# A change to a kernel

A Trainium2 kernel in Tile for eight cores. Each change is traced through the code before it is run; then its result is given, and at the end why.

## The inputs

From the reference program:

~~~python
kernel_name = 'mk_macaron_d1_jaxref_r8_5de910'
_drawn_inputs = setup_float32
def setup_float32(seed: int=0):
    np.random.seed(seed)
    _w = jnp.asarray
    def _L0_attn_setup():
        import jax, jax.numpy as jnp
        import numpy as np
        BATCH, SEQ, D_MODEL, STATE_DIM = (8, 256, 128, 128)
        def _cayley_circulant_eigenvalues(a_params, n):
            half_n = n // 2
            a_full = jnp.zeros((n,), dtype=a_params.dtype)
            a_full = a_full.at[1:half_n].set(a_params[:half_n - 1])
            a_full = a_full.at[half_n + 1:].set(-a_params[:half_n - 1][::-1])
            omega = jnp.fft.fft(a_full).imag
            w2 = omega * omega
            denom = 1.0 + w2
            return ((1.0 - w2) / denom + 1j * (-2.0 * omega / denom)).astype(jnp.complex64)
        key = jax.random.key(0)
        k1, k2, k3, k4 = jax.random.split(key, 4)
        u = jax.random.normal(k1, (BATCH, SEQ, D_MODEL), dtype=jnp.float32)
        a_params = jax.random.normal(k2, (STATE_DIM // 2,), dtype=jnp.float32) * 0.1
        B_w = jax.random.normal(k3, (STATE_DIM, D_MODEL), dtype=jnp.float32) / np.sqrt(D_MODEL).astype(np.float32)
        C_w = jax.random.normal(k4, (D_MODEL, STATE_DIM), dtype=jnp.float32) / np.sqrt(STATE_DIM).astype(np.float32)
        D = jnp.zeros((D_MODEL,), dtype=jnp.float32)
        return {'u': u, 'a_params': a_params, 'B_w': B_w, 'C_w': C_w, 'D': D}
    _L0_attn_in = _L0_attn_setup()
    def _L0_ffn_setup():
        import jax, jax.numpy as jnp
        import numpy as np
        B, S, D = (4, 256, 128)
        E = 8
        F = 512
        T = B * S
        CAP = 160
        key = jax.random.key(0)
        k1, k2, k3, k4 = jax.random.split(key, 4)
        inputs = jax.random.normal(k1, (B, S, D), dtype=jnp.float32)
        gate_w = jax.random.normal(k2, (D, E), dtype=jnp.float32) / np.sqrt(D)
        w1 = jax.random.normal(k3, (E, D, F), dtype=jnp.float32) / np.sqrt(D)
        w2 = jax.random.normal(k4, (E, F, D), dtype=jnp.float32) / np.sqrt(F)
        return {'inputs': inputs, 'gate_w': gate_w, 'w1': w1, 'w2': w2}
    _L0_ffn_in = _L0_ffn_setup()
    _d = {'L0_attn_u': _L0_attn_in['u'], 'L0_attn_a_params': _L0_attn_in['a_params'], 'L0_attn_B_w': _L0_attn_in['B_w'], 'L0_attn_C_w': _L0_attn_in['C_w'], 'L0_attn_D': _L0_attn_in['D'], 'L0_ffn_gate_w': _L0_ffn_in['gate_w'], 'L0_ffn_w1': _L0_ffn_in['w1'], 'L0_ffn_w2': _L0_ffn_in['w2']}
    _x0 = _d['L0_attn_u']
    _d['L0_attn_u'] = jax.random.normal(jax.random.fold_in(jax.random.key(0), 1), (8, 512, 128), dtype=_x0.dtype)
    del _x0
    return _d
def setup_float32(seed=0):
    import zlib
    import numpy as np
    out = dict(_drawn_inputs(seed))
    spreads = {'L0_attn_D': (0.0, 0.8)}
    factors = {}
    for name, (base, spread) in spreads.items():
        noise = np.random.default_rng([zlib.crc32(name.encode()), seed]).standard_normal(out[name].shape)
        drawn = base * np.exp(spread * noise) if base else spread * noise
        out[name] = jnp.asarray(drawn.astype(out[name].dtype))
    for name, factor in factors.items():
        out[name] = (out[name] * factor).astype(out[name].dtype)
    return out
def setup_inputs():
    return {k: jnp.asarray(v).astype(jnp.bfloat16) for k, v in setup_float32(0).items()}
~~~

## The kernel

This version passes the check below. Parts that the changes do not touch are left out, as marked.

~~~python
from contextlib import ExitStack
import ml_dtypes
import numpy as np
import concourse.bass as bass
from concourse import mybir
BF = mybir.dt.bfloat16
F32 = mybir.dt.float32
F16 = mybir.dt.float16
ALU = mybir.AluOpType
AF = mybir.ActivationFunctionType
AX = mybir.AxisListType
CAP = 160
NE = 8
STEP = CAP + 1
def input_shard_spec():
    m = ("core_a", "core_b", "hbm")
    return {
        "L0_attn_u": (m, None, None),
        "L0_ffn_w1": (m, None, None),
        "L0_ffn_w2": (m, None, None),
    }
def _consts():
# ... lines 23 to 27 left out
    slot = np.repeat(np.arange(1, CAP + 1), 2)[None, :].repeat(128, 0)
# ... lines 29 to 46 left out
    ssin = np.zeros((128, 128))
    nn = np.arange(1, 64)[:, None]
    s = -2.0 * np.sin(2 * np.pi * ((nn * k) % 128) / 128)
    ssin[0:63, :] = np.concatenate([s, s], 1)
# ... lines 51 to 55 left out
    w8 = np.tile(8.0 - np.arange(8), 4)[None, :].repeat(128, 0)
# ... lines 57 to 62 left out
    b16 = lambda *x: np.concatenate(x, 1).astype(ml_dtypes.bfloat16)
    bf = np.ascontiguousarray(np.concatenate([b16(a2m, slot), fa, b16(a2, tri, swap)], 1)).view(np.float32)
    fq = np.concatenate([q1, q2, p1, p2], 1).astype(np.float32)
    return bf, fq
class K:
    pass
class Bank:
    def __init__(self):
        self.tile = None
        self.left = 0
        self.use = {}
    def f32(self):
        return self.tile[:]
    def bf(self):
        return self.tile[:].bitcast(BF)
ORDER = """
41P 1P 42A 2V 40G 43P 0A 3V 44V 45P 6V 4V 46P 48P 47P 49V 7P 50V 8V 57P 51V 9V 52V 10V 53G 5V 54V 79G 11V 12V
59A 55V 71G 81P 107V 14V 13V 73G 99V 60A 15V 77G 100P 101V 58A 75G 61A 17V 64V 62A 16V 102P 82A 80S 103V 131A
104P 105V 124V 18V 56G 122V 128V 70G 72S 20V 63A 136G 134A 126V 106P 19V 125P 130A 74S 108V 123P 139G 21V 135P
129P 109V 140P 137G 65V 23V 22V 78S 132A 138P 25G 127P 133P 141P 88A 110P 90G 142A 24A 111V 76S 121V 89A 143P
27G 116V 145P 144A 149P 120V 147P 146A 118V 92P 150P 26G 29G 28A 91A 117V 30G 148P 31G 152A 66A 112V 114V 151A
119V 154G 113V 93A 95P 115V 153G 67V 94P 32A 33G 68V 97P 96V 34G 155P 177P 69V 35G 98A 156V 157V 36A 37G 38G
178V 158V 39G 161P 86A 83A 179V 201P 180V 202V 84P 162A 159A 183P 163P 184V 225P 160A 203V 181A 164A 207P 85V
204V 165V 185P 166P 182A 170P 205A 171P 208V 186A 87V 226V 209P 187V 231P 167A 206A 189P 227V 188P 232V 190V
228V 210A 191V 233P 168A 211V 229A 169V 213P 194P 212P 214V 230A 218P 192A 195P 215A 172P 219P 216A 173A 234V
237P 238A 193V 217V 235A 236P 240P 244P 196P 239V 220P 175P 174G 245P 176V 241P 197A 199P 221A 246P 223P 248P
242P 198G 200V 249P 247A 251P 224V 250P 252V 253V 254V 255V 222G 243V 260P 263A 265A 276P 257V 261P 268V 264A
262A 258V 269V 266A 256G 278V 267A 275G 259G 279P 280V 286V 281P 283P 270V 282V 271A 309A 303V 315G 285P 318G
305V 301V 316G 310A 304P 306P 302P 313A 319P 311A 277A 314P 307V 287V 272V 284V 273V 288V 308P 312P 317P 274V
320P 321A 289P 290A 295V 322P 323A 324P 298V 326P 328P 325A 327P 329P 300V 294V 331V 330A 299V 292V 291V 296V
293A 332G 333G 297V 334P 337P 335V 340P 338V 343P 336G 341V 344V 339G 342G 345G
"""
class Plan:
    HOP = 0.19
    SAME = {"V": 0.13, "A": 0.14, "G": 0.1, "P": 0.0, "S": 0.0}
    def __init__(self, avail):
        self.ops = []
        self.avail = dict(avail)
        self.writers, self.readers = {}, {}
    def op(self, eng, dur, fn, r=(), w=(), acc=(), lat=0.0, boost=0.0, own=0.0, also=()):
        o = K()
        o.also, o.own = dict(also), own
        o.eng, o.fn, o.lat, o.boost = eng, fn, lat, boost
        o.dur = dur if isinstance(dur, dict) else {e: dur for e in eng}
        o.i = len(self.ops)
        o.deps, o.at = set(), 0.0
        for t in tuple(r):
            assert t in self.writers or t in self.avail, t
            o.deps |= set(self.writers.get(t, ()))
            o.at = max(o.at, self.avail.get(t, 0.0))
        for t in w:
            o.deps |= set(self.writers.get(t, ())) | set(self.readers.get(t, ()))
        for t in r:
            self.readers.setdefault(t, []).append(o.i)
        for t in w:
            self.writers.setdefault(t, []).append(o.i)
        for t in acc:
            self.writers.setdefault(t, []).append(o.i)
        o.banks = [t for t in {*r, *w, *acc} if isinstance(t, Bank)]
        for b in o.banks:
            b.left += 1
        self.ops.append(o)
    def run(self, t0, tiles, filler):
        ops = self.ops
        n = len(ops)
        free = {e: t0 for e in "VAGPS"}
        banks = [(t0, t) for t in tiles]
        done, where = {}, {}
        last_pe = t0
        order = [(int(x[:-1]), x[-1]) for x in ORDER.split()]
        assert sorted(i for i, _ in order) == list(range(n))
        for i, e in order:
            o = ops[i]
            t = max(free[e], o.at)
            for b in o.banks:
                if b.tile is None:
                    banks.sort(key=lambda q: q[0])
                    at, b.tile = banks.pop(0)
                    t = max(t, at + self.HOP)
            for d in o.deps:
                t = max(t, done[d] + (self.SAME[e] if where[d] == e and not ops[d].lat else self.HOP))
            for b in o.banks:
                t = max([t] + [x + self.HOP for k, x in b.use.items() if k != e])
            dur = o.dur[e] * (1.45 if e == "P" and t < 8.2 else 1)
            if e == "P":
                filler(t - last_pe, t)
                last_pe = t + dur
            o.fn(e)
            free[e] = t + dur
            done[i] = t + dur + o.lat
            for x, d in o.also.items():
                free[x] += d
            where[i] = e
            for b in o.banks:
                b.use[e] = t + dur
                b.left -= 1
                if not b.left:
                    banks.append((t + dur, b.tile))
def kernel(tc, ins, outs):
    nc = tc.nc
    V, A, G, PE = nc.vector, nc.scalar, nc.gpsimd, nc.tensor
# ... lines 164 to 167 left out
    with ExitStack() as es:
        pool = es.enter_context(tc.sbuf_pool(name="sb", bufs=1))
        pp = es.enter_context(tc.psum_pool(name="ps", bufs=1))
        def T(shape, dt, name):
            return pool.tile(shape, dt, name=name)
        bank_tiles = [pp.tile([128, 512], F32, name=f"bank{k}") for k in range(8)]
        pfill = bank_tiles.pop()
        B = {}
# ... lines 176 to 184 left out
        fin = [T([128, 8, 256], BF, f"fin{h}") for h in range(2)]
        cc = es.enter_context(
            tc.collective(
                replica_groups=[list(range(8))],
                shared_outs=[t[:] for t in B.values()] + [t[:] for t in fin],
                sems=14,
            )
# ... lines 192 to 200 left out
        NA = 128 + 2 * CAP
        NB = NA + 2 * 298
        dum = T([128, 512], BF, "dum")
# ... lines 204 to 208 left out
        G.affine_select(out=ident, in_=ident, compare_op=ALU.not_equal, fill=1.0, base=0, pattern=[[-1, 128]],
                        channel_multiplier=1)
# ... lines 211 to 219 left out
        w2 = T([128, 4, 128], BF, "w2")
# ... lines 221 to 225 left out
        slot = cb[:, 128:NA].rearrange("p (s b) -> p s b", b=2)
        slot1 = slot[:, :, 0]
# ... lines 228 to 234 left out
        ones = T([128, 128], BF, "ones")
# ... lines 236 to 238 left out
        one = T([128, 1], F32, "one")
# ... lines 240 to 242 left out
        E = T([128, 2, 130], F32, "E")
# ... lines 244 to 249 left out
        def fill(n, w=256):
            for _ in range(n):
                PE.matmul(pfill[:, 0:w], lhsT=dum[:, 0:128], rhs=dum[:, 0:w], start=True, stop=True)
        R = Plan({"x0": 2.62, "cb1": 2.0, "gate": 2.7, "fa": 3.5, "ap": 3.5, "cb2": 3.5, "w1r": 4.0, "cb3": 4.4, "const": 0.5})
        E_ = {"V": V, "A": A, "G": G, "P": PE}
        def v(dur, fn, r=(), w=(), boost=0.0):
            R.op("V", dur, lambda e: fn(), r, w, boost=boost)
        def a(dur, fn, r=(), w=(), boost=0.0):
            R.op("A", dur, lambda e: fn(), r, w, boost=boost)
        def g(dur, fn, r=(), w=(), lat=0.0):
            R.op("G", dur, lambda e: fn(), r, w, lat=lat)
        def p(dur, fn, r=(), w=(), acc=(), boost=0.0):
            R.op("P", dur, lambda e: fn(), r, w, acc, boost=boost)
        def copy(da, dv_, out_, src, r, w, boost=0.0):
            R.op("AV", {"A": da, "V": dv_},
                 lambda e: A.copy(out_, src()) if e == "A" else V.tensor_copy(out_, src()), r, w, boost=boost)
        def mm(o, l, r, start=True, stop=True):
            PE.matmul(o, lhsT=l, rhs=r, start=start, stop=stop)
        def send(dur_lat, sem, dst, src, r, w, pat="R p f -> S p R f", **kw):
            def fn():
                inc = cc.remote_dma_broadcast_einops(dst, src, remote_sem=cc.sems[sem], repeat=pat, **kw)
                cc.wait_inc(cc.sems[sem], inc, acquire=[dst])
            R.op("G", 0.12, lambda e: fn(), r, w, lat=dur_lat, own=30.0)
# ... lines 273 to 282 left out
        v(0.07, lambda: V.tensor_copy(prefb[:], ptt[:, 8:16]), ["ptt"], ["prefb"])
        def late(name, key, dst, src, lat=2.3, own=1.0):
            R.op("G", 0.05, lambda e: G.memset(key, 0.0), ["me0"], ["g" + name], own=own)
            R.op("S", 0.42, lambda e: nc.sync.dma_start(out=dst, in_=src), ["g" + name], [name], lat=lat, own=own)
# ... lines 287 to 330 left out
        def route(M):
# ... lines 332 to 334 left out
                def lg(c=c):
                    o = M.pl.f32()[:, 8 * c:8 * c + 8]
                    mm(o, M.tok(c), ghi[:], True, False)
                    mm(o, M.tok(c), glo[:], False, True)
# ... lines 339 to 350 left out
            v(0.1, lambda: V.tensor_tensor(mask[:], w8, bc8(me[:]), op=ALU.is_equal), [f"me{s}"], [f"mask{s}"])
            def count():
                with nc.allow_low_precision("small exact counts"):
                    V.tensor_reduce(cnt[:], mask[:].rearrange("p c e -> p e c"), axis=AX.X, op=ALU.add)
# ... lines 355 to 358 left out
            def pvf():
                for c in range(4):
                    mm(pv.f32()[:, 128 * c:128 * c + 128], M.fin_tok(c), cen)
# ... lines 362 to 365 left out
                def pwf():
                    for c in range(4):
                        o = pw.f32()[:, 8 * c:8 * c + 8]
                        mm(o, M.fin_tok(c), ghi[:], True, False)
                        mm(o, M.fin_tok(c), glo[:], False, True)
# ... lines 371 to 374 left out
            for c in range(4):
                a(0.28, lambda c=c: A.activation(sq[:], pv.f32()[:, 128 * c:128 * c + 128], AF.Square,
                                                 accum_out=var[:, c:c + 1]), [pv], [f"var{s}{c}"])
            a(0.19, lambda: A.activation(rs[:], var[:], AF.Ln, scale=1.0 / 128, bias=eps[:]),
              [f"var{s}{c}" for c in range(4)], [f"lnv{s}"])
            a(0.1, lambda: A.activation(rs[:], rs[:], AF.Exp, scale=-0.5), [f"lnv{s}"], [f"rs{s}"])
            lw = lambda: pw.f32()[:, 0:32].rearrange("p (c e) -> p c e", c=4)
            mxw, mk = mx, f"mx{s}"
            if M.fresh:
                mxw, mk = T([128, 4], F32, f"mxw{s}"), f"mxw{s}"
                v(0.1, lambda: V.tensor_reduce(mxw[:], lw(), axis=AX.X, op=ALU.max), [pw], [mk])
            dl = T([128, 4, 8], F32, f"dl{s}")
            w = M.w = T([128, 4], F32, f"w{s}")
            v(0.1, lambda: V.tensor_tensor(dl[:], lw(), bc8(mxw[:]), op=ALU.subtract), [pw, mk], [f"dl{s}"])
            v(0.1, lambda: V.tensor_tensor(dl[:], dl[:], bc8(rs[:]), op=ALU.mult), [f"dl{s}", f"rs{s}"], [f"dm{s}"])
            a(0.12, lambda: A.activation(dl[:], dl[:], AF.Exp), [f"dm{s}"], [f"de{s}"])
            v(0.1, lambda: V.tensor_reduce(w[:], dl[:], axis=AX.X, op=ALU.add), [f"de{s}"], [f"w1{s}"])
            v(0.08, lambda: V.reciprocal(w[:], w[:]), [f"w1{s}"], [f"w2{s}"])
            v(0.08, lambda: V.scalar_tensor_tensor(w[:], w[:], 0.5, rs[:], op0=ALU.mult, op1=ALU.mult),
              [f"w2{s}", f"rs{s}"], [f"w{s}"])
        def expert(M, sizes, na, ng):
            s = M.s
            m = T([128, 32], BF, f"mem{s}")
            cs = T([128, 32], BF, f"cs{s}")
            sl = T([128, 16, 2], BF, f"sl{s}")
            pz = Bank()
            v(0.14, lambda: V.tensor_scalar(m[:], B["m", s][:].rearrange("p r c -> p (r c)"), eid8, None,
                                            op0=ALU.is_equal), [f"mall{s}", "ptt"], [f"m{s}"])
            p(0.03, lambda: mm(pz.f32()[:, 0:32], a2m, m[:], True, False), [f"m{s}", "cb2"], [pz])
            v(0.12, lambda: V.tensor_tensor_scan(cs[:], m[:], zero32[:], 0.0, op0=ALU.add, op1=ALU.add),
              [f"m{s}"], [f"cs{s}"])
            p(0.03, lambda: mm(pz.f32()[:, 0:32], ones[:], cs[:], False, True), [f"cs{s}"], [pz])
            v(0.1, lambda: V.tensor_scalar(sl[:].rearrange("p a b -> p (a b)"), pz.f32()[:, 0:32], -8192.0, None,
                                           op0=ALU.add), [pz], [f"sl{s}"])
            pf = Bank()
            full = T([1, 1], mybir.dt.int32, f"full{s}")
            p(0.03, lambda: mm(pf.f32()[0:1, 0:1], cs[:, 15:16], ones[:, 0:1]), [f"cs{s}"], [pf])
            v(0.08, lambda: V.tensor_copy(full[:], pf.f32()[0:1, 0:1]), [pf], [f"full{s}"])
            po = Bank()
            po3 = lambda: po.f32()[:, 0:32].rearrange("p (c e) -> p c e", c=4)
            def own_pos():
                mm(po3(), a2, M.mask[:], True, False)
                for c in range(4):
                    mm(po3()[:, c:, :], ones[:], M.mask[:, c, :].unsqueeze(1).to_broadcast([128, 4 - c, 8]), False, False)
                for r in range(7):
                    mm(po3(), prefb[:, r:r + 1].to_broadcast([128, 128]), b4(B["c", s][:, r, :]), False, r == 6)
            p(0.4, own_pos, [f"mask{s}", f"call{s}", "cb3", "prefb"], [po])
            t8 = T([128, 4, 9], F32, f"t8{s}")
            gr = T([128, 4], F16, f"gr{s}")
            v(0.07, lambda: V.tensor_scalar(t8[:, :, 8], M.me[:], -float(STEP), None, op0=ALU.mult), [f"me{s}"], [f"t9{s}"])
            v(0.11, lambda: V.scalar_tensor_tensor(t8[:, :, 0:8], po3(), float(STEP), M.mask[:], op0=ALU.min, op1=ALU.mult),
              [po, f"mask{s}"], [f"t8{s}"])
            def red():
                with nc.allow_low_precision("exact integers"):
                    V.tensor_reduce(gr[:], t8[:], axis=AX.X, op=ALU.add)
            v(0.1, red, [f"t8{s}", f"t9{s}"], [f"gr{s}"])
            pb = Bank()
            def pbf():
                for c in range(4):
                    o = pb.f32()[:, 128 * c:128 * c + 128]
                    mm(o, gr[:, c:c + 1].to_broadcast([128, 128]), ident16)
            p(0.27, pbf, [f"gr{s}", "id16"], [pb])
            gb = T([128, 512], F16, f"gb{s}")
            copy(0.48, 0.6, gb[:], lambda: pb.f32(), [pb], [f"gb{s}"], boost=2.2)
            st = M.st = [T([128, 512], BF, f"st{s}_{k}") for k in range(10)]
            std = T([128, 512], BF, f"std{s}")
            def stf(e, k):
                if e == "V":
                    V.tensor_scalar(st[k][:], gb[:], gs[:, k:k + 1], None, op0=ALU.is_equal)
                else:
                    A.activation(std[:], gb[:], AF.Square, scale=-1.0, bias=gs[:, k:k + 1])
                    A.activation(st[k][:], std[:], AF.Relu, scale=-1.0, bias=one[:])
            for k in range(10):
                R.op("AV", {"A": 1.37, "V": 0.263}, lambda e, k=k: stf(e, k), [f"gb{s}", "fa"], [f"st{s}{k}"],
                     boost=0.22 * (9 - k))
            px = Bank()
            q = [0]
            order = (0, 2, 4, 6, 1, 3, 5, 7)
            def pairs(g0, n):
                a = order[g0]
                assert order[g0:g0 + n] == tuple(range(a, a + 2 * n, 2))
                return sl[:, a:a + 2 * n - 1:2, :]
            def gather(t, g0, key, span):
                def fn():
                    for jj in span:
                        j = 2 * order[g0 + jj // 2] + jj % 2
                        mm(px.f32()[:, 0:CAP], M.chunk(j // 4, j % 4), t[:, jj // 2, :, jj % 2], q[0] == 0, q[0] == 15)
                        q[0] += 1
                x = f"xall{s}" if order[g0] % 2 else f"xallh{s}"
                p(0.083 * len(span), fn, [key, x], [], [px])
            g0 = 0
            for i, n in enumerate(sizes):
                t = T([128, n, CAP, 2], BF, f"oh{s}_{i}")
                v(0.065 + 0.168 * n, lambda t=t, g0=g0, n=n: V.tensor_tensor(
                    t[:], slot.unsqueeze(1).to_broadcast([128, n, CAP, 2]),
                    pairs(g0, n).unsqueeze(2).to_broadcast([128, n, CAP, 2]), op=ALU.is_equal),
                  [f"sl{s}", "cb2"], [f"oh{s}{i}"], boost=0.6 * (len(sizes) - i))
                gather(t, g0, f"oh{s}{i}", range(2 * n))
                g0 += n
            for i in range(na):
                t = T([128, 1, CAP, 2], BF, f"oha{s}_{i}")
                d2 = T([128, 1, CAP, 2], BF, f"d2{s}_{i}")
                for j in range(2):
                    a(0.32, lambda j=j, d2=d2, g0=g0: A.activation(d2[:, 0, :, j], slot1, AF.Square, scale=-1.0,
                                                                  bias=pairs(g0, 1)[:, 0, j:j + 1]),
                      [f"sl{s}", "cb2"], [f"d2{s}{i}{j}"])
                for j in range(2):
                    a(0.32, lambda j=j, d2=d2, t=t: A.activation(t[:, 0, :, j], d2[:, 0, :, j], AF.Relu, scale=-1.0,
                                                                 bias=one[:]), [f"d2{s}{i}{j}"], [f"oha{s}{i}{j}"])
                    gather(t, g0, f"oha{s}{i}{j}", [j])
                g0 += 1
            for i in range(ng):
                t = T([128, 1, CAP, 2], BF, f"ohg{s}_{i}")
                slf = T([128, 2], F32, f"slf{s}_{i}")
                g(0.13, lambda slf=slf, g0=g0: G.tensor_copy(slf[:], pairs(g0, 1)[:, 0, :]), [f"sl{s}"], [f"slf{s}{i}"])
                for j in range(2):
                    g(0.66, lambda j=j, t=t, slf=slf: G.tensor_scalar(t[:, 0, :, j], slot1, slf[:, j:j + 1], None,
                                                                      op0=ALU.is_equal),
                      [f"slf{s}{i}"], [f"ohg{s}{i}{j}"])
                    gather(t, g0, f"ohg{s}{i}{j}", [j])
                g0 += 1
            assert g0 == 8
            def rest():
                n = nc.values_load(full[0:1, 0:1], engines=[mybir.EngineType.DVE, mybir.EngineType.PE], min_val=0,
                                   max_val=2048, skip_runtime_bounds_check_because="a count over 2048 tokens")
                with tc.If(n < CAP):
                    for i in range(4):
                        t = T([128, 2, CAP, 2], BF, f"ohr{s}_{i}")
                        V.tensor_tensor(t[:], slot.unsqueeze(1).to_broadcast([128, 2, CAP, 2]),
                                        sl[:, 8 + 2 * i:10 + 2 * i, :].unsqueeze(2).to_broadcast([128, 2, CAP, 2]),
                                        op=ALU.is_equal)
                        for jj in range(4):
                            j = 16 + 4 * i + jj
                            mm(px.f32()[:, 0:CAP], M.chunk(j // 4, j % 4), t[:, jj // 2, :, jj % 2], False, j == 31)
            R.op("P", 0.15, lambda e: rest(), [px, f"full{s}"], [], [px], also={"V": 0.35, "A": 0.1, "G": 0.1})
            xe = T([128, CAP], BF, f"xe{s}")
            copy(0.185, 0.23, xe[:], lambda: px.f32()[:, 0:CAP], [px], [f"xe{s}"], boost=1.6)
            h = T([128, 4, CAP], BF, f"h{s}")
            for half in range(2):
                ph = Bank()
                def hf(half=half, ph=ph):
                    for b in range(2):
                        mm(ph.f32()[:, b * CAP:(b + 1) * CAP], w1c[:, :, 2 * half + b], xe[:])
                def relu(e, half=half, ph=ph):
                    src = ph.f32()[:, 0:2 * CAP].rearrange("p (b s) -> p b s", b=2)
                    if e == "A":
                        A.activation(h[:, 2 * half:2 * half + 2, :], src, AF.Relu)
                    else:
                        V.tensor_scalar(h[:, 2 * half:2 * half + 2, :], src, 0.0, None, op0=ALU.max)
                p(0.17, hf, [f"xe{s}", "w1c"], [ph])
                R.op("AV", {"A": 0.32, "V": 0.4}, relu, [ph], [f"h{s}{half}"])
            y1 = T([128, 128], BF, f"y1{s}")
            y2 = T([32, 128], BF, f"y2{s}")
            py, py2 = Bank(), Bank()
            for half in range(2):
                def yf(half=half):
                    for f in (2 * half, 2 * half + 1):
                        mm(py.f32()[:, 0:128], h[:, f, 0:128], w2[:, f, :], f == 0, f == 3)
                p(0.13, yf, [f"h{s}{half}", "w2"], [py], boost=0.5)
            for half in range(2):
                def yf2(half=half):
                    for f in (2 * half, 2 * half + 1):
                        mm(py2.f32()[0:32, 0:128], h[:, f, 128:160], w2[:, f, :], f == 0, f == 3)
                p(0.13, yf2, [f"h{s}{half}", "w2"], [py2])
            copy(0.16, 0.2, y1[:], lambda: py.f32()[:, 0:128], [py], [f"y1{s}"])
            copy(0.16, 0.2, y2[:], lambda: py2.f32()[0:32, 0:128], [py2], [f"y2{s}"])
            send(0.95, 4 * s + 3, B["ya", s][:], y1[:], [f"y1{s}"], [f"ya{s}"])
            send(1.0, 9 + s, B["yb", s][:], y2[:], [f"y2{s}"], [f"yb{s}"], pat="R (g p) f -> S (R p) g f",
                 sizes={"p": 16})
        def combine(M, c, pc):
            s = M.s
            def fn():
                for k in range(10):
                    rhs = B["ya", s][:, k, :] if k < 8 else B["yb", s][:, k - 8, :]
                    mm(pc.f32()[:, 0:128], M.st_tok(k, c), rhs, k == 0, k == 9)
            p(0.66, fn, [f"st{s}{k}" for k in range(10)] + [f"ya{s}", f"yb{s}"], [pc])
        M0 = K()
        M0.s, M0.fresh = 0, False
        def send_x0(h):
            inc = cc.remote_dma_broadcast_einops(
                B["x", 0, h][:], x0[:, 2 * h:2 * h + 2, :].rearrange("p c d -> p (c d)"), remote_sem=cc.sems[12 * h],
                repeat="R p f -> S p R f")
            cc.wait_inc(cc.sems[12 * h], inc, acquire=[B["x", 0, h][:]])
        R.op("G", 0.12, lambda e: send_x0(0), ["x0"], acc=["xall0", "xallh0"], lat=1.9, own=30.0)
        xT0 = T([128, 4, 128], BF, "xT0")
        M0.tok = M0.fin_tok = lambda c: xT0[:, c, :]
        M0.tokk = M0.fin_tokk = lambda c: f"xT0{c // 2}"
        M0.chunk = lambda r, c: B["x", 0, c // 2][:, r, 128 * (c % 2):128 * (c % 2) + 128]
        M0.st_tok = lambda k, c: M0.st[k][:, 128 * c:128 * c + 128]
        M0.pl = Bank()
        for half in range(2):
            q = Bank()
            def tf(half=half, q=q):
                for c in range(2):
                    PE.transpose(q.bf()[:, 128 * c:128 * c + 128], x0[:, 2 * half + c, :], ident)
            p(0.22, tf, ["x0", "cb1"], [q])
            copy(0.26, 0.2, xT0[:, 2 * half:2 * half + 2, :],
                 lambda q=q: q.bf()[:, 0:256].rearrange("p (c n) -> p c n", c=2), [q], [f"xT0{half}"])
        route(M0)
        R.op("G", 0.12, lambda e: send_x0(1), ["cnt0"], acc=["xall0"], lat=2.0, own=20.0)
        late("bw", bw[0:1, 0:1], bw[:], ins["L0_attn_B_w"][:, :])
        late("dv", dv[0:1, :], dv[:], ins["L0_attn_D"][:].rearrange("(p a) -> p a", a=1))
        late("cw", cw[0:1, 0:1], cw[:], ins["L0_attn_C_w"][:, :])
        late("fq", fq[0:1, 0:1], fq[:], d_fq[:, :], 2.5)
        late("w2", w2[0:1, 0, 0:1], w2[:], ins["L0_ffn_w2"][0, :, :].rearrange("(p a) d -> p a d", a=4))
        w1c = T([128, 128, 4], BF, "w1c")
        pw1 = Bank()
        p(0.43, lambda: mm(pw1.f32(), cen, w1r[:]), ["w1r", "cb1"], [pw1], boost=2)
        copy(0.48, 0.6, w1c[:].rearrange("p b a -> p (b a)"), lambda: pw1.f32(), [pw1], ["w1c"], boost=1)
        a(0.31, lambda: A.copy(tabT[:], E[:, :, 0:128]), [f"E{x}{k}" for x in "cs" for k in range(8)], ["tabT"])
        pt_ = Bank()
        def ttf():
            for h in range(2):
                PE.transpose(pt_.bf()[:, 128 * h:128 * h + 128], tabT[:, h, :], ident)
# ... lines 589 to 613 left out
        def m12f():
            mm(pn.f32()[:, 0:128], p1, cwT[:])
            mm(pn.f32()[:, 128:256], p2, cwT[:])
# ... lines 617 to 620 left out
        x2 = [T([128, 128], BF, f"x2_{c}") for c in range(4)]
# ... lines 622 to 629 left out
        M1.chunk = lambda r, c: B["x", 1, c][:, r, :]
        M1.st_tok = lambda k, c: M1.st[k][:].rearrange("q (p c) -> q p c", c=4)[:, :, c]
# ... lines 632 to 641 left out
        incs = []
        def block(c):
# ... lines 644 to 664 left out
            def trif():
                for h in range(2):
                    mm(pG.f32()[:, 0:128], pr[c][:, 128 * h:128 * h + 128], tri, h == 0, h == 1)
# ... lines 668 to 674 left out
                def glf(e):
                    if e == "A":
                        A.activation(gl[:, c:c + 1], pG.f32()[:, 127:128], AF.Identity, bias=car[:, c:c + 1])
                    else:
                        V.tensor_tensor(gl[:, c:c + 1], pG.f32()[:, 127:128], car[:, c:c + 1], op=ALU.add)
# ... lines 680 to 691 left out
            def yf():
                for h in range(2):
                    mm(py.f32()[:, 0:128], hh[c][:, h, :], m12[:, h, :], False, h == 1)
            p(0.13, yf, [f"hh{c}", "m12"], [py])
            copy(0.16, 0.2, x2[c][:], lambda: py.f32()[:, 0:128], [py], [f"x2{c}"])
            def bx():
                incs.append(cc.remote_dma_broadcast_einops(
                    B["x", 1, c][:], x2[c][:], remote_sem=cc.sems[4], repeat="R p f -> S p R f"))
                if len(incs) == 4:
                    cc.wait_inc(cc.sems[4], sum(incs), acquire=[B["x", 1, k][:] for k in range(4)])
# ... lines 702 to 710 left out
            else:
                p(0.07, lambda: mm(q2.f32()[:, 0:128], ident, xTs[c][:], True, False), [f"xTs{c}", f"tri{c}"], [q2])
                p(0.07, lambda: mm(q2.f32()[:, 0:128], pvb[c][:, 256:384], ident, False, False), [f"pvb{c}"], [q2])
                def yft():
                    for h in range(2):
                        mm(q2.f32()[:, 0:128], m12[:, h, :], hh[c][:, h, :], False, h == 1)
                p(0.13, yft, [f"hh{c}", "m12"], [q2], boost=0.5)
                copy(0.16, 0.2, xT1[:, 128 * c:128 * c + 128], lambda: q2.f32()[:, 0:128], [q2], [f"xT1{c}"])
        for c in range(4):
            block(c)
        route(M1)
        M1.later()
        pxf = Bank()
        xf = T([128, 4, 128], BF, "xf")
        def xff():
            for c in range(4):
                mm(pxf.f32()[:, 128 * c:128 * c + 128], M1.fin_tok(c), ident)
        p(0.27, xff, [f"xT1{c}" for c in range(4)], [pxf])
        a(0.48, lambda: A.copy(xf[:].rearrange("p c d -> p (c d)"), pxf.f32()), [pxf], ["xf"])
        expert(M1, (1, 2, 1, 2), 1, 1)
        finc = []
        x3 = [T([128, 2, 128], BF, f"x3{h}") for h in range(2)]
        for c in range(4):
            pc = Bank()
            combine(M1, c, pc)
            v(0.27, lambda c=c, pc=pc: V.scalar_tensor_tensor(
                x3[c // 2][:, c % 2, :], pc.f32()[:, 0:128], M1.w[:, c:c + 1], xf[:, c, :], op0=ALU.mult, op1=ALU.add),
              [pc, "w1", "xf"], [f"x3{c}"])
            def bf_(c=c):
                finc.append(cc.remote_dma_broadcast_einops(
                    fin[c // 2][:, :, 128 * (c % 2):128 * (c % 2) + 128], x3[c // 2][:, c % 2, :],
                    remote_sem=cc.sems[8 if c < 2 else 11], repeat="R p f -> S p R f"))
                if c % 2:
                    cc.wait_inc(cc.sems[8 if c < 2 else 11], finc[c - 1] + finc[c], acquire=[fin[c // 2][:]])
            R.op("G", 0.12, lambda e, f=bf_: f(), [f"x3{c}"], acc=[f"fin{c // 2}"], lat=1.4, own=30.0)
        fill(9)
        def filler(gap, t):
            if t < 8.2:
                fill(int((gap - 0.08) / 0.107), 128)
            elif gap > 0.8:
                fill(int((gap - 0.25) / 0.14))
            elif gap > 0.18:
                fill(int((gap - 0.06) / 0.072), 128)
# ... lines 754 to 756 left out
        for h in range(2):
            nc.sync.dma_start(out=dst[:, :, 256 * h:256 * h + 256], in_=fin[h][:])
~~~

## The check

Each version is built for the chip and then run in the instruction-level simulator with its race detector on. The run must end, and the outputs must be finite and agree with the reference within bounds. A version can fail by a data race, a semaphore race, a deadlock, NaN or inf, wrong values, a read of memory that it has not written, or a refusal by the build. The simulator fills memory that was never written with NaN and refuses most reads of bytes that still belong to an earlier tile. Tile gives a tile its slot at its first write; tiles of one tag take their slots in the order in which the code first writes them, while other ready work may be reordered; a deadlock over slots is found when the kernel is built.

## Change 1, to the kernel above

~~~diff
--- before.py
+++ after.py
@@ -76,21 +76,22 @@
     def bf(self):
         return self.tile[:].bitcast(BF)
 ORDER = """
-41P 1P 42A 2V 40G 43P 0A 3V 44V 45P 6V 4V 46P 48P 47P 49V 7P 50V 8V 57P 51V 9V 52V 10V 53G 5V 54V 79G 11V 12V
-59A 55V 71G 81P 107V 14V 13V 73G 99V 60A 15V 77G 100P 101V 58A 75G 61A 17V 64V 62A 16V 102P 82A 80S 103V 131A
-104P 105V 124V 18V 56G 122V 128V 70G 72S 20V 63A 136G 134A 126V 106P 19V 125P 130A 74S 108V 123P 139G 21V 135P
-129P 109V 140P 137G 65V 23V 22V 78S 132A 138P 25G 127P 133P 141P 88A 110P 90G 142A 24A 111V 76S 121V 89A 143P
-27G 116V 145P 144A 149P 120V 147P 146A 118V 92P 150P 26G 29G 28A 91A 117V 30G 148P 31G 152A 66A 112V 114V 151A
-119V 154G 113V 93A 95P 115V 153G 67V 94P 32A 33G 68V 97P 96V 34G 155P 177P 69V 35G 98A 156V 157V 36A 37G 38G
-178V 158V 39G 161P 86A 83A 179V 201P 180V 202V 84P 162A 159A 183P 163P 184V 225P 160A 203V 181A 164A 207P 85V
-204V 165V 185P 166P 182A 170P 205A 171P 208V 186A 87V 226V 209P 187V 231P 167A 206A 189P 227V 188P 232V 190V
-228V 210A 191V 233P 168A 211V 229A 169V 213P 194P 212P 214V 230A 218P 192A 195P 215A 172P 219P 216A 173A 234V
-237P 238A 193V 217V 235A 236P 240P 244P 196P 239V 220P 175P 174G 245P 176V 241P 197A 199P 221A 246P 223P 248P
-242P 198G 200V 249P 247A 251P 224V 250P 252V 253V 254V 255V 222G 243V 260P 263A 265A 276P 257V 261P 268V 264A
-262A 258V 269V 266A 256G 278V 267A 275G 259G 279P 280V 286V 281P 283P 270V 282V 271A 309A 303V 315G 285P 318G
-305V 301V 316G 310A 304P 306P 302P 313A 319P 311A 277A 314P 307V 287V 272V 284V 273V 288V 308P 312P 317P 274V
-320P 321A 289P 290A 295V 322P 323A 324P 298V 326P 328P 325A 327P 329P 300V 294V 331V 330A 299V 292V 291V 296V
-293A 332G 333G 297V 334P 337P 335V 340P 338V 343P 336G 341V 344V 339G 342G 345G
+41P 1P 42A 43P 2V 3V 44V 6V 45P 46P 48P 47P 7P 0A 40G 4V 49V 5V 50V 57P 8V 61A 51V 9V 58A 81P 59A 52V 11V 10V
+64V 54V 60A 12V 128V 55V 53G 79G 71G 13V 14V 99V 73G 101V 77G 104P 75G 106P 15V 16V 100P 105V 102P 62A 103V
+17V 82A 80S 56G 109V 70G 18V 122G 63A 117A 127P 107V 72S 20V 120A 110V 125G 108V 19V 111P 123G 65V 112P 116A
+114P 129V 126P 118A 121P 21V 115P 124P 74S 113P 130V 119P 88A 131P 66A 23V 143A 90G 22V 67V 78S 24A 146P 144P
+132A 25G 68V 145A 26G 76S 27G 69V 148P 147V 135V 149P 133V 150P 29G 28A 139V 89A 140V 151P 138V 152A 92P 94P
+136V 153A 30G 93A 31G 32A 154G 97P 91A 155G 95P 141V 33G 161P 35G 34G 36A 162P 159P 37G 142V 158P 134V 163P
+156P 38G 165P 157P 137V 164P 96V 160P 166V 98A 39G 167V 168V 187P 188P 171P 213P 86A 212P 172A 189V 173P 190V
+169A 194P 83A 214V 191V 84P 237P 170A 219P 174A 195V 192A 215V 85V 196P 216V 193A 175V 87V 238P 220V 217A 176P
+221P 239V 197A 180P 177A 198V 244P 240V 245V 218A 200P 201V 222A 181P 241V 199P 202V 205P 223V 178A 246P 242A
+179V 225P 243A 203A 224P 226V 182P 227A 230P 247V 206P 204V 228A 231P 183A 250P 251A 248A 249P 253P 207P 229V
+208A 252V 257P 232P 258P 185P 210P 233A 184G 259P 235P 186A 254P 209G 211V 261P 262P 260A 255P 236V 264P 256A
+234G 263P 273P 265V 266V 278A 267V 289P 268V 269G 320V 270V 274P 271V 281V 277A 276A 291V 293V 296P 275A 292P
+279A 282V 280A 283V 298P 297V 290A 294P 295V 300V 288G 272G 299V 284A 314G 301V 302V 319P 315G 285V 303P 321V
+309A 305P 304P 306P 308A 286V 310A 312A 316P 311P 322V 307P 317G 287V 313P 318P 323P 335A 336P 338P 324A 339A
+337V 332V 340P 341P 344A 333V 326V 327V 329V 346G 325V 342P 330V 334V 343P 350P 352P 353P 328V 349P 345A 347G
+331A 348P 351P 357P 354P 355P 356P 361P 360P 369P 358V 362V 365P 364P 368P 359G 366V 363G 370V 367G 371G
 """
 class Plan:
     HOP = 0.19
@@ -99,7 +100,7 @@
         self.ops = []
         self.avail = dict(avail)
         self.writers, self.readers = {}, {}
-    def op(self, eng, dur, fn, r=(), w=(), acc=(), lat=0.0, boost=0.0, own=0.0, also=()):
+    def op(self, eng, dur, fn, r=(), w=(), acc=(), lat=0.0, boost=0.0, own=0.0, also=(), after=()):
         o = K()
         o.also, o.own = dict(also), own
         o.eng, o.fn, o.lat, o.boost = eng, fn, lat, boost
@@ -118,6 +119,10 @@
             self.writers.setdefault(t, []).append(o.i)
         for t in acc:
             self.writers.setdefault(t, []).append(o.i)
+        o.after = set()
+        for t in after:
+            o.after |= set(self.writers[t])
+        o.after -= o.deps
         o.banks = [t for t in {*r, *w, *acc} if isinstance(t, Bank)]
         for b in o.banks:
             b.left += 1
@@ -408,8 +413,77 @@
                                            op0=ALU.add), [pz], [f"sl{s}"])
             pf = Bank()
             full = T([1, 1], mybir.dt.int32, f"full{s}")
-            p(0.03, lambda: mm(pf.f32()[0:1, 0:1], cs[:, 15:16], ones[:, 0:1]), [f"cs{s}"], [pf])
-            v(0.08, lambda: V.tensor_copy(full[:], pf.f32()[0:1, 0:1]), [pf], [f"full{s}"])
+            p(0.03, lambda: mm(pf.f32()[:, 0:16], ones[:], m[:, 0:16]), [f"m{s}"], [pf])
+            def fullf():
+                with nc.allow_low_precision("small exact counts"):
+                    V.tensor_reduce(full[:], pf.f32()[0:1, 0:16], axis=AX.X, op=ALU.add)
+            v(0.08, fullf, [pf], [f"full{s}"])
+            px = Bank()
+            p(0.08, lambda: mm(px.f32()[:, 0:CAP], M.chunk(0, 0), dum[:, 0:CAP], True, False), [f"m{s}", f"xallh{s}"],
+              [], [px])
+            q = [0]
+            order = (0, 2, 4, 6, 1, 3, 5, 7)
+            def pairs(g0, n):
+                a = order[g0]
+                assert order[g0:g0 + n] == tuple(range(a, a + 2 * n, 2))
+                return sl[:, a:a + 2 * n - 1:2, :]
+            def gather(t, g0, key, span):
+                def fn():
+                    for jj in span:
+                        j = 2 * order[g0 + jj // 2] + jj % 2
+                        mm(px.f32()[:, 0:CAP], M.chunk(j // 4, j % 4), t[:, jj // 2, :, jj % 2], False, q[0] == 15)
+                        q[0] += 1
+                x = f"xall{s}" if order[g0] % 2 else f"xallh{s}"
+                p(0.083 * len(span), fn, [key, x, f"rest{s}"], [], [px])
+            tiles = []
+            g0 = 0
+            for i, n in enumerate(sizes):
+                t = T([128, n, CAP, 2], BF, f"oh{s}_{i}")
+                v(0.065 + 0.168 * n, lambda t=t, g0=g0, n=n: V.tensor_tensor(
+                    t[:], slot.unsqueeze(1).to_broadcast([128, n, CAP, 2]),
+                    pairs(g0, n).unsqueeze(2).to_broadcast([128, n, CAP, 2]), op=ALU.is_equal),
+                  [f"sl{s}", "cb2"], [f"oh{s}{i}"], boost=0.6 * (len(sizes) - i))
+                tiles.append((t, g0, n))
+                g0 += n
+            def rest():
+                n = nc.values_load(full[0:1, 0:1], engines=[mybir.EngineType.DVE, mybir.EngineType.PE], min_val=0,
+                                   max_val=2048, skip_runtime_bounds_check_because="a count over 2048 tokens")
+                with tc.If(n < CAP):
+                    for i in range(4):
+                        t = T([128, 2, CAP, 2], BF, f"ohr{s}_{i}")
+                        V.tensor_tensor(t[:], slot.unsqueeze(1).to_broadcast([128, 2, CAP, 2]),
+                                        sl[:, 8 + 2 * i:10 + 2 * i, :].unsqueeze(2).to_broadcast([128, 2, CAP, 2]),
+                                        op=ALU.is_equal)
+                        for jj in range(4):
+                            j = 16 + 4 * i + jj
+                            mm(px.f32()[:, 0:CAP], M.chunk(j // 4, j % 4), t[:, jj // 2, :, jj % 2], False, False)
+            R.op("P", 0.63, lambda e: rest(), [px, f"full{s}"], [f"rest{s}"], [px], also={"V": 0.2},
+                 after=[f"oh{s}{i}" for i in range(len(sizes))] + [f"xall{s}"])
+            for i, (t, first, n) in enumerate(tiles):
+                gather(t, first, f"oh{s}{i}", range(2 * n))
+            for i in range(na):
+                t = T([128, 1, CAP, 2], BF, f"oha{s}_{i}")
+                d2 = T([128, 1, CAP, 2], BF, f"d2{s}_{i}")
+                for j in range(2):
+                    a(0.32, lambda j=j, d2=d2, g0=g0: A.activation(d2[:, 0, :, j], slot1, AF.Square, scale=-1.0,
+                                                                  bias=pairs(g0, 1)[:, 0, j:j + 1]),
+                      [f"sl{s}", "cb2"], [f"d2{s}{i}{j}"])
+                for j in range(2):
+                    a(0.32, lambda j=j, d2=d2, t=t: A.activation(t[:, 0, :, j], d2[:, 0, :, j], AF.Relu, scale=-1.0,
+                                                                 bias=one[:]), [f"d2{s}{i}{j}"], [f"oha{s}{i}{j}"])
+                    gather(t, g0, f"oha{s}{i}{j}", [j])
+                g0 += 1
+            for i in range(ng):
+                t = T([128, 1, CAP, 2], BF, f"ohg{s}_{i}")
+                slf = T([128, 2], F32, f"slf{s}_{i}")
+                g(0.13, lambda slf=slf, g0=g0: G.tensor_copy(slf[:], pairs(g0, 1)[:, 0, :]), [f"sl{s}"], [f"slf{s}{i}"])
+                for j in range(2):
+                    g(0.66, lambda j=j, t=t, slf=slf: G.tensor_scalar(t[:, 0, :, j], slot1, slf[:, j:j + 1], None,
+                                                                      op0=ALU.is_equal),
+                      [f"slf{s}{i}"], [f"ohg{s}{i}{j}"])
+                    gather(t, g0, f"ohg{s}{i}{j}", [j])
+                g0 += 1
+            assert g0 == 8
             po = Bank()
             po3 = lambda: po.f32()[:, 0:32].rearrange("p (c e) -> p c e", c=4)
             def own_pos():
@@ -423,7 +497,7 @@
             gr = T([128, 4], F16, f"gr{s}")
             v(0.07, lambda: V.tensor_scalar(t8[:, :, 8], M.me[:], -float(STEP), None, op0=ALU.mult), [f"me{s}"], [f"t9{s}"])
             v(0.11, lambda: V.scalar_tensor_tensor(t8[:, :, 0:8], po3(), float(STEP), M.mask[:], op0=ALU.min, op1=ALU.mult),
-              [po, f"mask{s}"], [f"t8{s}"])
+              [po, f"mask{s}", f"rest{s}"], [f"t8{s}"])
             def red():
                 with nc.allow_low_precision("exact integers"):
                     V.tensor_reduce(gr[:], t8[:], axis=AX.X, op=ALU.add)
@@ -447,66 +521,6 @@
             for k in range(10):
                 R.op("AV", {"A": 1.37, "V": 0.263}, lambda e, k=k: stf(e, k), [f"gb{s}", "fa"], [f"st{s}{k}"],
                      boost=0.22 * (9 - k))
-            px = Bank()
-            q = [0]
-            order = (0, 2, 4, 6, 1, 3, 5, 7)
-            def pairs(g0, n):
-                a = order[g0]
-                assert order[g0:g0 + n] == tuple(range(a, a + 2 * n, 2))
-                return sl[:, a:a + 2 * n - 1:2, :]
-            def gather(t, g0, key, span):
-                def fn():
-                    for jj in span:
-                        j = 2 * order[g0 + jj // 2] + jj % 2
-                        mm(px.f32()[:, 0:CAP], M.chunk(j // 4, j % 4), t[:, jj // 2, :, jj % 2], q[0] == 0, q[0] == 15)
-                        q[0] += 1
-                x = f"xall{s}" if order[g0] % 2 else f"xallh{s}"
-                p(0.083 * len(span), fn, [key, x], [], [px])
-            g0 = 0
-            for i, n in enumerate(sizes):
-                t = T([128, n, CAP, 2], BF, f"oh{s}_{i}")
-                v(0.065 + 0.168 * n, lambda t=t, g0=g0, n=n: V.tensor_tensor(
-                    t[:], slot.unsqueeze(1).to_broadcast([128, n, CAP, 2]),
-                    pairs(g0, n).unsqueeze(2).to_broadcast([128, n, CAP, 2]), op=ALU.is_equal),
-                  [f"sl{s}", "cb2"], [f"oh{s}{i}"], boost=0.6 * (len(sizes) - i))
-                gather(t, g0, f"oh{s}{i}", range(2 * n))
-                g0 += n
-            for i in range(na):
-                t = T([128, 1, CAP, 2], BF, f"oha{s}_{i}")
-                d2 = T([128, 1, CAP, 2], BF, f"d2{s}_{i}")
-                for j in range(2):
-                    a(0.32, lambda j=j, d2=d2, g0=g0: A.activation(d2[:, 0, :, j], slot1, AF.Square, scale=-1.0,
-                                                                  bias=pairs(g0, 1)[:, 0, j:j + 1]),
-                      [f"sl{s}", "cb2"], [f"d2{s}{i}{j}"])
-                for j in range(2):
-                    a(0.32, lambda j=j, d2=d2, t=t: A.activation(t[:, 0, :, j], d2[:, 0, :, j], AF.Relu, scale=-1.0,
-                                                                 bias=one[:]), [f"d2{s}{i}{j}"], [f"oha{s}{i}{j}"])
-                    gather(t, g0, f"oha{s}{i}{j}", [j])
-                g0 += 1
-            for i in range(ng):
-                t = T([128, 1, CAP, 2], BF, f"ohg{s}_{i}")
-                slf = T([128, 2], F32, f"slf{s}_{i}")
-                g(0.13, lambda slf=slf, g0=g0: G.tensor_copy(slf[:], pairs(g0, 1)[:, 0, :]), [f"sl{s}"], [f"slf{s}{i}"])
-                for j in range(2):
-                    g(0.66, lambda j=j, t=t, slf=slf: G.tensor_scalar(t[:, 0, :, j], slot1, slf[:, j:j + 1], None,
-                                                                      op0=ALU.is_equal),
-                      [f"slf{s}{i}"], [f"ohg{s}{i}{j}"])
-                    gather(t, g0, f"ohg{s}{i}{j}", [j])
-                g0 += 1
-            assert g0 == 8
-            def rest():
-                n = nc.values_load(full[0:1, 0:1], engines=[mybir.EngineType.DVE, mybir.EngineType.PE], min_val=0,
-                                   max_val=2048, skip_runtime_bounds_check_because="a count over 2048 tokens")
-                with tc.If(n < CAP):
-                    for i in range(4):
-                        t = T([128, 2, CAP, 2], BF, f"ohr{s}_{i}")
-                        V.tensor_tensor(t[:], slot.unsqueeze(1).to_broadcast([128, 2, CAP, 2]),
-                                        sl[:, 8 + 2 * i:10 + 2 * i, :].unsqueeze(2).to_broadcast([128, 2, CAP, 2]),
-                                        op=ALU.is_equal)
-                        for jj in range(4):
-                            j = 16 + 4 * i + jj
-                            mm(px.f32()[:, 0:CAP], M.chunk(j // 4, j % 4), t[:, jj // 2, :, jj % 2], False, j == 31)
-            R.op("P", 0.15, lambda e: rest(), [px, f"full{s}"], [], [px], also={"V": 0.35, "A": 0.1, "G": 0.1})
             xe = T([128, CAP], BF, f"xe{s}")
             copy(0.185, 0.23, xe[:], lambda: px.f32()[:, 0:CAP], [px], [f"xe{s}"], boost=1.6)
             h = T([128, 4, CAP], BF, f"h{s}")
@@ -524,7 +538,7 @@
                 p(0.17, hf, [f"xe{s}", "w1c"], [ph])
                 R.op("AV", {"A": 0.32, "V": 0.4}, relu, [ph], [f"h{s}{half}"])
             y1 = T([128, 128], BF, f"y1{s}")
-            y2 = T([32, 128], BF, f"y2{s}")
+            y2 = T([128, 128], BF, f"y2{s}")
             py, py2 = Bank(), Bank()
             for half in range(2):
                 def yf(half=half):
@@ -534,20 +548,24 @@
             for half in range(2):
                 def yf2(half=half):
                     for f in (2 * half, 2 * half + 1):
-                        mm(py2.f32()[0:32, 0:128], h[:, f, 128:160], w2[:, f, :], f == 0, f == 3)
+                        mm(py2.f32()[:, 0:128], h[:, f, CAP - 128:CAP], w2[:, f, :], f == 0, f == 3)
                 p(0.13, yf2, [f"h{s}{half}", "w2"], [py2])
             copy(0.16, 0.2, y1[:], lambda: py.f32()[:, 0:128], [py], [f"y1{s}"])
-            copy(0.16, 0.2, y2[:], lambda: py2.f32()[0:32, 0:128], [py2], [f"y2{s}"])
+            copy(0.16, 0.2, y2[96:128, :], lambda: py2.f32()[96:128, 0:128], [py2], [f"y2{s}"])
             send(0.95, 4 * s + 3, B["ya", s][:], y1[:], [f"y1{s}"], [f"ya{s}"])
-            send(1.0, 9 + s, B["yb", s][:], y2[:], [f"y2{s}"], [f"yb{s}"], pat="R (g p) f -> S (R p) g f",
+            send(1.0, 9 + s, B["yb", s][:], y2[96:128, :], [f"y2{s}"], [f"yb{s}"], pat="R (g p) f -> S (R p) g f",
                  sizes={"p": 16})
         def combine(M, c, pc):
             s = M.s
-            def fn():
-                for k in range(10):
+            left = [10]
+            def part(ks):
+                for k in ks:
                     rhs = B["ya", s][:, k, :] if k < 8 else B["yb", s][:, k - 8, :]
-                    mm(pc.f32()[:, 0:128], M.st_tok(k, c), rhs, k == 0, k == 9)
-            p(0.66, fn, [f"st{s}{k}" for k in range(10)] + [f"ya{s}", f"yb{s}"], [pc])
+                    mm(pc.f32()[:, 0:128], M.st_tok(k, c), rhs, left[0] == 10, left[0] == 1)
+                    left[0] -= 1
+            for ks in ([(k,) for k in range(10)] if c == 0 else [range(8), range(8, 10)]):
+                p(0.066 * len(ks), lambda ks=ks: part(ks), [f"st{s}{k}" for k in ks] + [f"ya{s}" if ks[0] < 8 else f"yb{s}"],
+                  [], [pc], boost=0.3 * (3 - c))
         M0 = K()
         M0.s, M0.fresh = 0, False
         def send_x0(h):
@@ -742,7 +760,8 @@
                     remote_sem=cc.sems[8 if c < 2 else 11], repeat="R p f -> S p R f"))
                 if c % 2:
                     cc.wait_inc(cc.sems[8 if c < 2 else 11], finc[c - 1] + finc[c], acquire=[fin[c // 2][:]])
-            R.op("G", 0.12, lambda e, f=bf_: f(), [f"x3{c}"], acc=[f"fin{c // 2}"], lat=1.4, own=30.0)
+            R.op("G", 0.12, lambda e, f=bf_: f(), [f"x3{c}"], [f"snt{c}"], acc=[f"fin{c // 2}"], lat=1.4, own=30.0,
+                 after=[f"snt{c - 1}"] if c else [])
         fill(9)
         def filler(gap, t):
             if t < 8.2:
~~~

### Trace

1. Hunks in order.
 - `ORDER` gets 372 entries instead of 346.
 - `Plan.op` gains `after`, stored in `o.after`.
 - `expert`: `full` now comes from `ones` and `m[:, 0:16]` in bank `pf`; bank `px` opens with a matmul of `M.chunk(0, 0)` by `dum`; `rest` moves ahead of the gathers under a new key `rest{s}`; the gathers never start; `t8` reads `rest{s}`; the old gather block goes.
 - `y2` becomes [128, 128], with rows 96:128 used; `py2` is written on 128 partitions.
 - `combine` is split into 10 or 2 parts.
 - The `fin` sends get keys `snt{c}`.

2. Does the `assert` on `ORDER` hold? Each `expert` adds one op (the `dum` matmul), so 2. `combine` adds 9 for c = 0 and 1 for each of the other three, so 12 per call set and 24 for both. 346 + 26 = 372, and the entries run 0 to 371. Closed.

3. `after` is never read by `run`, so only `deps` raise (`done[d]`) when an op is issued too early. Each `after` has to be checked by hand.
 - Counting back from 371, M1's combines are 348–357 (parts), 358V, 359G, then 363G, 367G, 371G. The order issues 359, 363, 367, 371, so `finc[c - 1] + finc[c]` is right.
 - M1's `expert` is 291–347, with sends 346 and 347. Counting from `m`: 291V m, 292P pz, 293V cs, 294P, 295V sl, 296P pf, 297V full, 298P the `dum` matmul, 299–302V one-hots, 303P `rest`, 304–307P gathers.
 - 300V, 299V, 301V and 302V all precede 303P. Closed for the one-hots.

4. Is the count unchanged? Columns 0 to 15 of `m`, summed over partitions by `ones` and then over 16 columns by `V.tensor_reduce`, give the total that `cs[:, 15:16]` gave. The input is one PSUM operand of shape [1, 16], the output [1, 1] int32, under `allow_low_precision`. Closed.

5. `px` flags. The `dum` matmul starts. `rest` reads `px`, so it follows; each gather reads `rest{s}`, so it follows too. All of those pass False for start, and the sixteenth gather matmul stops (`q[0] == 15`). The Trainium skill's PSUM page states that a matmul without the first flag adds where the bit is set; the first matmul sets it for all 160 columns. The value added is zero only if `dum` is zero; its fill is in lines 204 to 208, left out. `full` and `sl` precede `rest` in the order.

6. `y2`: `h[:, f, 32:160]` gives 128 output rows, and row 96 + i is slot 128 + i. Rows 96:128 are copied at the same partitions (start 96, a quadrant) and only they are sent, so the unwritten rows 0 to 95 are never read. Closed.

7. `combine`: `left[0]` counts at issue, so the first part issued starts and the last stops; 361P before 360P is harmless. `x3` reads `pc`, hence all of its writers. Closed.

8. What does the new opening matmul of `px` read, and which wait covers it? For M0, `chunk(0, 0)` is `B["x", 0, 0]`. `send_x0(0)` sends and at once waits on `cc.sems[0]` with `acquire`. M0's `dum` matmul is op 106 (49 before its last send, 155, as 298 is before 347), and it reads `xallh0`, whose writer is that send. Closed.

9. For M1, `chunk(0, 0)` is `B["x", 1, 0][:, 0, :]`, written by remote broadcasts in `bx`. Each `bx` only appends; the wait is `if len(incs) == 4: cc.wait_inc(cc.sems[4], sum(incs), acquire=[... for k in range(4)])`. So no block of `B["x", 1, ·]` is acquired until the fourth `bx` is issued.

10. Where is the fourth `bx`? Its registration is among the lines left out, but the GpSimd entries locate it. After the M0 expert's sends (154G, 155G) and beyond the `late` loads, the entries are 184G, 209G, 234G, 269G, 272G, 288G, then 314G onward in the M1 expert. Counting `route(M1)` back from 287V (the final `w`): 286V, 285V, 284A, 283V, 282V, 281V, 280A, 279A, 275–278A, 274P `pwf`, 273P `pvf`. That puts 271V at the count and 270V at the mask, and leaves 269G and 272G to the `me` and `cnt` exchanges. 289P is `pxf` and 290A is `xf`, so 288G is what `M1.later()` registers. Three `bx` fall 25 apart (184, 209, 234), and 288G is the only one left for the fourth.

11. The order reads `298P 297V 290A 294P 295V 300V 288G 272G`. So 298P is traced before 288G. Could a dependency forbid that? If `xallh1` had 288 among its writers, `done[288]` would raise in `run`; a schedule fitted to these deps implies that it names earlier sends only. Either way, the read of `B["x", 1, 0]` is emitted ahead of the only wait on `cc.sems[4]`. In the version before, the gathers (old 304P on) came after 275G, the same send.

12. Does some other wait order it? `m` (291V) needs `mall1`, which arrives after the other cores issued their `me` sends; those follow 184G on their queue. The Trainium skill's DMA page says that completion is not FIFO per issuing engine and that only the full semaphore count means the data landed. So the `mall1` wait does not order the payload of block 0. The bytes have probably landed by then, but nothing orders the remote write with the PE's read.

13. `rest` (303P) and the gathers come after 288G, so they are covered; the uncovered access is 298P alone. M0's `rest` at 111P follows 70G, the second `send_x0`.

14. Weighing: flags, counts, shapes and send order close. The `dum` matmul of M1 reads a remotely written block before its semaphore wait, on every schedule that keeps this order. The likely first report is a data race on `B["x", 1, 0]`. A build error over order, or an unwritten read, is less likely. The remaining doubt lies in the hidden registration of `bx`.

Verdict before the run: it fails with a data race (chance of passing: 24 in 100).

### Result

The version failed with a data race.

~~~text
concourse.bass_interp.WorkerRaceCondition: Worker process crashed during simulation: 4 (exit code 1), 6 (exit code 1)
Worker 4 raised bass_rust.RaceCondition: Multi-core race on xall10_118: prior op issued by core 0, current op issued by core 3 (detected on core 3)
READ(xall10_118) without proper synchronization with prior op WRITE(xall10_118) that updates collective_4_88 to 52, but this READ only waited on collective_4_88 >= 0.
Prior Instruction I-707 :  PL RemoteDMABroadcastHostgenTriggerAnt wait:S[Activation_88]>=48 out=[dt.bfloat16@xall10_118_set:[[1024, 128], [1, 1024]]] in=[dt.bfloat16@x2_0_247_set:[[128, 128], [1, 128]]] contiguous_bytes=256 remote_sem=105 remote_sem_name=collective_4_88 local_sem_update=SyncUpdate(sync_type='semaphore', id=128, ant_name='DMAHOSTGEN3_88', update_mode='sem-add-imm', update_value=16, update_reg=None) src_stride_d=0 src_stride_i=262144 src_stride_j=0 dst_stride_s=256 dst_stride_i=262144 dst_stride_j=0 dim_i=128 dim_j=1 dst_shared=False cce=0 cce_dtype=0 replica_group_size=8 port_p [cut]
Current Instruction I-1379 :  PE Ldweights wait:S[DMAHOSTGEN3_88]>=32 in=[dt.bfloat16@xall10_118_set:[[1024, 128], [1, 128]]] tile_size=(128, 128) tile_position=(0, 0)  layer=timed_kernel
Prior Instruction Traceback:
File "kernel.py", line 773, in kernel
R.run(2.45, bank_tiles, filler)
File "kernel.py", line 155, in run
o.fn(e)
File "kernel.py", line 720, in <lambda>
later = lambda: R.op("G", 0.12, lambda e: bx(), [f"x2{c}"] + (["me1"] if c == 3 else []), own=1.0,
File "kernel.py", line 716, in bx
incs.append(cc.remote_dma_broadcast_einops(
~~~

## Trying a fix

Steps 9 to 11 found this. The racing read is I-1379, the PE load of xall10_118, the chunk(0, 0) operand of entry 298P; the unmet semaphore is collective_4_88, `cc.sems[4]`, waited only to 0. The repair must issue 298P after 288G and still before `rest`, 303P.

~~~diff
--- before.py
+++ after.py
@@ -89,5 +89,5 @@
 208A 252V 257P 232P 258P 185P 210P 233A 184G 259P 235P 186A 254P 209G 211V 261P 262P 260A 255P 236V 264P 256A
 234G 263P 273P 265V 266V 278A 267V 289P 268V 269G 320V 270V 274P 271V 281V 277A 276A 291V 293V 296P 275A 292P
-279A 282V 280A 283V 298P 297V 290A 294P 295V 300V 288G 272G 299V 284A 314G 301V 302V 319P 315G 285V 303P 321V
+279A 282V 280A 283V 297V 290A 294P 295V 300V 288G 298P 272G 299V 284A 314G 301V 302V 319P 315G 285V 303P 321V
 309A 305P 304P 306P 308A 286V 310A 312A 316P 311P 322V 307P 317G 287V 313P 318P 323P 335A 336P 338P 324A 339A
 337V 332V 340P 341P 344A 333V 326V 327V 329V 346G 325V 342P 330V 334V 343P 350P 352P 353P 328V 349P 345A 347G
~~~

After 288G the declaration with `acquire` exists, so the PE load waits for the total of all four broadcasts, and `rest` and the gathers follow it. The entry count stays 372, and no operation between the two places takes a new bank, though `px` may get a different freed one. Nothing that 288G needs depends on 298P, so a cycle is unlikely. What remains is a second fault hidden behind the race, likely around the If or the rearranged banks. Chance of passing: 84 in 100.

The patched version passed the check.

The pass confirms that tracing 298P after 288G removes the race, and that the order and bank choices it brings build and agree in the simulator; the patched version was not run on a chip. It cures the fault. It opens `px` later, though still before `rest`: the PE queue now holds there for all four broadcasts. "The repair must issue 298P after 288G" is too strong: a local operand for the opening matmul would also avoid the read, untested.

## Why change 1 failed

The rule comes from the tools: `cc.wait_inc`, as called here, executes nothing; it makes this core's later accesses to the buffers in `acquire` wait. A read traced before it inherits no wait.

Before the change the first M1 gather, 304P, came after 275G, the fourth `bx` of that version.

On a chip only the checker objects: the block meets `dum`, which the passing run indicates is zero, so finite early bytes add nothing to `px`; early NaN bits were not run.

The trace in hindsight. The trace's forecast was right, and steps 9 to 11 decided it. Step 8 says `send_x0(0)` "sends and at once waits"; in fact `cc.wait_inc` only declares the count, and 106P itself waits, being traced after 40G. The counts recounted (372 entries, ops 291 to 347, 106, 288) hold. Step 10 placed the fourth `bx` in left-out lines by inference, and step 11 guessed that `xallh1` omits 288; the traceback's `later` with `me1` for `c == 3` and the run's reaching simulation support both. Step 5's doubt over `dum` is eased by the patched version, which passes with the same matmul.

To carry over. When a hand-kept issue order gains an early read of a buffer filled by peers, find the `wait_inc` whose `acquire` lists it and check that it is traced before the read, above all where one declaration serves several sends.
